# A change to a kernel

A Trainium2 kernel in raw Bass. Each change is traced through the code before it is run; then its result is given, and at the end why.

## The inputs

The reference program's inputs, by name, type and shape:

~~~text
x: float32 [6250, 256]
src: int32 [200000]
dst: int32 [200000]
L0_gnn_Wv: float32 [256, 256]
L0_gnn_bv: float32 [256]
L0_gnn_wq: float32 [256]
L0_gnn_bq: float32 []
L0_gnn_wk: float32 [256]
L0_gnn_bk: float32 []
L1_gnn_W1: float32 [256, 256]
L1_gnn_W2: float32 [256, 256]
L1_gnn_b: float32 [256]
~~~

## The kernel

This version passes the check below. Parts that the changes do not touch are left out, as marked.

~~~python
import concourse.bass as bass
from concourse import mybir
from contextlib import ExitStack
N, D, E = 6250, 256, 200000
P = 125
NB = N // P
T = 34
TC = T // 2
WIN = T * 128
RMAX = -(-E // WIN)
TW = 264
ONE, QC, RS = D, D + 1, D
EC = E // P
SPL = 160
NS = E // SPL
HT = EC // NB
BIG = 1e28
NODST = 7000.0
UP = 1
# ... lines 20 to 27 stand in the diff
    tab0 = nc.dram_tensor("tab0", (N, TW), f32).ap()
    tab1 = nc.dram_tensor("tab1", (N, TW), f32).ap()
    x1d = nc.dram_tensor("x1d", (N, D), f32).ap()
    ctx = ExitStack()
    with ctx:
        def sb(name, shape, dt=f32):
            return ctx.enter_context(nc.sbuf_tensor(name, shape, dt))
        def pb(name, shape, dt=f32):
            return ctx.enter_context(nc.psum_tensor(name, shape, dt))
        def sem(name):
# ... lines 38 to 44 stand in the diff
        oh_lo = oh_lo_m[:].rearrange("p (t s) -> p t s", s=P)
        oh_hi = sb("oh_hi", [P, HT, NB], bf16)
        src_lo = sb("src_lo", [P, EC], u8)
        src_hi = sb("src_hi", [P, EC], u8)
        slot_i = sb("slot_i", [128, 128], i32)
        slot = sb("slot", [128, 128])
        slot_b = sb("slot_b", [128, 128], bf16)
# ... lines 52 to 58 stand in the diff
        first = sb("first", [128, RMAX + 1])
        later = sb("later", [128, RMAX + 1])
        rstep_i = sb("rstep_i", [1, RMAX + 1], i32)
        rstep = sb("rstep", [1, RMAX + 1])
        Wv_s = sb("Wv_s", [128, 2, D])
# ... lines 64 to 70 stand in the diff
        nmr = sb("nmr", [P, NB])
        rstd1 = sb("rstd1", [P, NB])
        nmr1 = sb("nmr1", [P, NB])
        kcol = sb("kcol", [P, NB])
        mcol = sb("mcol", [P, NB])
        outdeg = sb("outdeg", [P, NB])
        sod = sb("sod", [P, NB])
        rso = sb("rso", [P, NB])
        filled = sb("filled", [P, NB])
        stats = sb("stats", [P, NB, 6])
        hn = [sb(f"hn{h}", [P, D]) for h in range(2)]
        hT = [sb(f"hT{h}", [128, 4, P]) for h in range(2)]
        trow = [sb(f"trow{h}", [P, TW]) for h in range(2)]
        junk = sb("junk", [P, D])
        xt = [sb(f"xt{h}", [P, D]) for h in range(2)]
        x1t = [sb(f"x1t{h}", [P, D]) for h in range(2)]
# ... lines 87 to 95 stand in the diff
        chunk_f = sb("chunk_f", [NB + 1, SPL])
        chunk_i = sb("chunk_i", [NB + 1, 1], u32)
        st_row = sb("st_row", [1, NB + 1])
        gap = sb("gap", [1, NB])
        rnd_f = sb("rnd_f", [1, RMAX + 4])
        rnd = sb("rnd", [1, 1], i32)
# ... lines 102 to 105 left out
        dsts = wts[0][0:P, :, :].rearrange("p a b -> p (a b)")[:, EC:2 * EC].bitcast(i32)
# ... lines 107 to 110 left out
        XH = NB // 2
        xs = [rows[h][0:P, :, :].rearrange("p a b -> p (a b)")[:, 0:XH * D]
              .rearrange("p (t d) -> p t d", d=D) for h in range(2)]
        ps_q = pb("ps_q", [128, 512])
        ps_k = pb("ps_k", [128, 512])
        ps_m = pb("ps_m", [128, 512])
        ps_h = pb("ps_h", [128, 512])
        ps_a = [pb(f"ps_a{h}", [128, 512]) for h in range(2)]
        ps_t = pb("ps_t", [128, 4, 128])
        ps_o = pb("ps_o", [128, 512])
        ps_tt = [ps_t[:], ps_o[:].rearrange("p (c n) -> p c n", n=128)]
        names = """edges_in consts_in x_in0 x_in1 xhalf iotas dve_iota pairs_made pairs_out pads_made split_made
# ... lines 123 to 139 stand in the diff
            return col.unsqueeze(1).to_broadcast([col.shape[0], n, w])
        def over_slots(col, n, w):
            return col.unsqueeze(2).to_broadcast([col.shape[0], n, w])
        def settle(eng):
            eng.sem_inc(S["settled"], 1)
# ... lines 145 to 148 left out
        def _(sp):
# ... lines 150 to 152 left out
            for h in range(2):
                sp.dma_start(xs[h], xv[:, h * XH:(h + 1) * XH, :]).then_inc(S[f"x_in{h}"], 16)
            sp.wait_ge(S["split_made"], 1)
            sp.dma_start(splits.rearrange("(p s) -> p s", p=P), spl_s[:]).then_inc(S["split_out"], 16)
            sp.wait_ge(S["split_out"], 16)
            sp.dma_start(spl_b, splits.unsqueeze(0).to_broadcast([NB + 1, NS])).then_inc(S["split_in"], 16)
            sp.wait_ge(S["pairs_made"], 1)
# ... lines 160 to 165 stand in the diff
            sp.dma_start(st_row[:], startd.unsqueeze(0)).then_inc(S["start_in"], 16)
            sp.wait_ge(S["pairs_out"], 32)
            sp.wait_ge(S["windows_made"], 1)
            sp.dma_start(wind, win).then_inc(S["windows_out"], 16)
            with sp.Fori(0, XH) as p:
                for h in range(2):
                    sp.wait_ge(S["h_row"], UP + 2 * p + h + 1)
                    sp.dma_start(tab0[bass.ds((2 * p + h) * P, P), :], trow[h][:]).then_inc(S["pre_tab"], 16)
# ... lines 174 to 189 stand in the diff
            sp.wait_ge(S["f_out0"], 16 + KR * 16)
            sp.wait_ge(S["f_out1"], 16 + KR * 16)
            sp.wait_ge(S["rs_made"], 1)
            with nc.allow_non_contiguous_dma(reason="one column of the table"):
                sp.dma_start(tab1.rearrange("(t p) c -> p t c", p=P)[:, :, RS:RS + 1], rso[:].unsqueeze(2)) \
                    .then_inc(S["rs_out"], 16)
            with sp.Fori(0, R) as r:
# ... lines 197 to 210 stand in the diff
            nc.gpsimd.iota(slot_i[:], [[1, 128]], base=0, channel_multiplier=0).then_inc(S["iotas"], 1)
# ... lines 212 to 218 stand in the diff
            nc.gpsimd.memset(first[:, 1:RMAX + 1], 0.0).then_inc(S["iotas"], 1)
            nc.gpsimd.memset(outdeg[:], 0.0).then_inc(S["iotas"], 1)
            nc.gpsimd.memset(mcol[:], -1e30).then_inc(S["iotas"], 1)
            for h in range(2):
                nc.gpsimd.memset(trow[h][:, D:TW], 0.0).then_inc(S["pool_c"], 1)
                pool.wait_ge(S["pool_c"], h + 1)
                nc.gpsimd.memset(trow[h][:, ONE:ONE + 1], 1.0).then_inc(S["iotas"], 1)
            nc.gpsimd.memset(padi[:, :, 0:1], 0).then_inc(S["pool_c"], 1)
# ... lines 227 to 233 stand in the diff
            nc.gpsimd.tensor_scalar(tmp_hi, tmp_hi, -0.5, None, ALU.add).then_inc(S["pool_c"], 1)
            pool.wait_ge(S["pool_c"], 6)
            nc.gpsimd.tensor_scalar(tmp_hi, tmp_hi, MAGIC, None, ALU.add).then_inc(S["pool_c"], 1)
            pool.wait_ge(S["pool_c"], 7)
            nc.gpsimd.tensor_scalar(tmp_hi, tmp_hi, -MAGIC, None, ALU.add).then_inc(S["pool_c"], 1)
            pool.wait_ge(S["pool_c"], 8)
            nc.gpsimd.tensor_copy(src_hi[:], tmp_hi).then_inc(S["lohi"], 1)
            nc.gpsimd.tensor_scalar(tmp_lo, tmp_hi, -float(P), None, ALU.mult).then_inc(S["lohi"], 1)
# ... lines 242 to 247 left out
            R = rounds(pool)
# ... lines 249 to 266 left out
        def _(dve):
            V = nc.vector
            made = [0, 0]
            def own(ins):
                made[0] += 1
                ins.then_inc(S["dve_c"], 1)
                dve.wait_ge(S["dve_c"], made[1] + made[0])
            dve.wait_ge(S["edges_in"], 32)
# ... lines 275 to 281 stand in the diff
            own(V.tensor_copy(base[:], base_i[:]))
            own(V.tensor_copy(rstep[:], rstep_i[:]))
            V.tensor_scalar(ident[:], slot[:], part[:, 0:1], None, ALU.is_equal).then_inc(S["dve_iota"], 1)
            own(V.tensor_scalar(thr[:], part[:], float(P), None, ALU.mult))
# ... lines 286 to 291 left out
            for h in range(2):
                dve.wait_ge(S[f"x_in{h}"], 16)
                for t in range(XH):
                    last = V.bn_stats(stats[:, h * XH + t, :], xs[h][:, t, :])
# ... lines 296 to 311 left out
            V.tensor_tensor(src_lo[:], tmp_lo, srcs, ALU.add).then_inc(S["lohi"], 1)
# ... lines 313 to 316 left out
            own(V.tensor_scalar(win, win, float(E), None, ALU.min))
            own(V.tensor_tensor(gap[:], st_row[:, 1:NB + 1], st_row[:, 0:NB], ALU.subtract))
            own(V.tensor_reduce(rnd_f[:, 0:1], gap[:], AX.X, ALU.max))
            own(V.tensor_scalar(rnd_f[:, 2:2 + RMAX], rstep[:, 0:RMAX], rnd_f[:, 0:1], None, ALU.is_lt))
            own(V.tensor_reduce(rnd_f[:, 1:2], rnd_f[:, 2:2 + RMAX], AX.X, ALU.add))
            V.tensor_scalar(rnd[:], rnd_f[:, 1:2], 1.0, None, ALU.max).then_inc(S["windows_made"], 1)
            dve.wait_ge(S["consts_in"], 9 * 16)
            made[1], start = made[0], made[0]
            made[0] = 0
            n_own = 3
            with dve.Fori(0, XH) as p:
                for h in range(2):
                    made[0] = 0
                    made[1] = start + (2 * p + h) * n_own
                    t = 2 * p + h
                    dve.wait_ge(S["h_ps"], t + 1)
                    if h == 0:
                        dve.wait_ge(S["pre_tab"], 16 + 32 * p)
                    own(V.tensor_tensor(trow[h][:, 0:D], ps_a[h][0:P, 0:D], bv_s[:], ALU.add))
                    own(V.tensor_tensor_reduce(out=junk[:], in0=trow[h][:, 0:D], in1=wq_s[:], scale=1.0, scalar=0.0,
                                               op0=ALU.mult, op1=ALU.add, accum_out=sm[:, 0:1]))
                    own(V.tensor_tensor_reduce(out=junk[:], in0=trow[h][:, 0:D], in1=wk_s[:], scale=1.0, scalar=0.0,
                                               op0=ALU.mult, op1=ALU.add, accum_out=sm[:, 1:2]))
                    V.tensor_scalar(kcol[:, bass.ds(t, 1)], sm[:, 1:2], bqk[:, 1:2], None, ALU.add)
# ... lines 341 to 441 stand in the diff
                    k = j + R * XH
                    for h in range(2):
                        i, b = 2 * j + h, 2 * p + h
                        col = bass.ds(b, 1)
                        made[0], made[1] = 0, start0 + n_pre + i * n_own
# ... lines 447 to 453 left out
                        dve.wait_ge(S[f"used{h}1"], UP + k)
                        own(V.tensor_tensor(w[:], over_tiles(slot[:, 0:P], T, P), over_slots(ndl[h][:], T, P), ALU.is_equal))
                        for c in range(2):
                            part_ = w[:, c * TC:(c + 1) * TC, :]
                            dve.wait_ge(S[f"got{h}{c}"], TC * 16 * (k + 1))
                            V.tensor_tensor(part_, part_,
# ... lines 460 to 468 stand in the diff
                        V.scalar_tensor_tensor(out=F[h][:], in0=av, scalar=rso[:, col], in1=F[h][:],
                                               op0=ALU.mult, op1=ALU.mult).then_inc(S["up_made"], 1)
                        dve.wait_ge(S["o_ps"], i + 1)
                        dve.wait_ge(S[f"y_out{h}"], 16 + 16 * j)
                        own(V.scalar_tensor_tensor(out=y[h][:], in0=ps_o[0:P, 0:D], scalar=filled[:, col], in1=b1_s[:],
                                                   op0=ALU.mult, op1=ALU.add))
                        dve.sem_inc(S["o_read"], 1)
# ... lines 476 to 488 left out
        def _(act):
            A = nc.scalar
            for w_s, w_d in ((Wv_s, Wv), (W1_s, W1), (W2_s, W2)):
                act.dma_start(w_s[:], w_d.rearrange("(c p) n -> p c n", p=128)).then_inc(S["consts_in"], 16)
            for r_s, r_d in ((bv_s, bv), (wq_s, wq), (wk_s, wk), (b1_s, b1)):
                act.dma_start(r_s[:], r_d.unsqueeze(0).to_broadcast([P, D])).then_inc(S["consts_in"], 16)
            for c, s_d in enumerate((bq, bk)):
                act.dma_start(bqk[:, c:c + 1], s_d.unsqueeze(0).to_broadcast([P, 1])).then_inc(S["consts_in"], 16)
            for n, name in enumerate(stores):
                act.dma_start(primed[:, n:n + 1], bq.unsqueeze(0)).then_inc(S[name], 16)
# ... lines 499 to 541 stand in the diff
                with act.Fori(0, XH) as p:
                    j = r * XH + p
                    for h in range(2):
                        i, b = 2 * j + h, 2 * p + h
                        col = bass.ds(b, 1)
                        act.wait_ge(S[f"x1_in{h}"], 16 * (j + 1))
                        act.wait_ge(S["upT_made"], UP + i)
                        A.activation(F[h][:], xt[h][:], ACT.Relu, bias=nmr1[:, col],
# ... lines 550 to 555 stand in the diff
                        act.dma_start(out[bass.ds(b * P, P), :], y[h][:]).then_inc(S[f"y_out{h}"], 16)
        @block.tensor
        def _(pe):
            TE = nc.tensor
            for name in counters:
# ... lines 561 to 582 stand in the diff
                for c in range(2):
                    pe.wait_ge(S[f"w_made{h}{c}"], UP + k + 1)
                    for t in range(c * TC, (c + 1) * TC):
                        last = TE.matmul(ps_a[h][0:P, 0:width], wts[h][:, t, :], rows[h][:, t, 0:width],
                                         start=(t == 0), stop=(t == T - 1))
                    last.then_inc(S[f"used{h}{c}"], 1)
            with pe.Fori(0, R) as r:
                with pe.Fori(0, XH) as p:
# ... lines 591 to 603 stand in the diff
                        for t in range(HT):
                            last = TE.matmul(ps_h[0:P, 0:NB], oh_lo[:, t, :], oh_hi[:, t, :], start=(t == 0), stop=(t == HT - 1))
                        last.then_inc(S["hist_ps"], 1)
            with pe.Fori(0, R) as r:
                with pe.Fori(0, XH) as p:
# ... lines 609 to 644 left out
~~~

## The check

Each version is built for the chip and then run in the instruction-level simulator with its race detector on. The run must end, and the outputs must be finite and agree with the reference within bounds. A version can fail by a data race, a semaphore race, a deadlock, NaN or inf, wrong values, a read of memory that it has not written, or a refusal by the build. The simulator fills memory that was never written with NaN and refuses most reads of bytes that still belong to an earlier tile.

## Change 1, to the kernel above

~~~diff
--- before.py
+++ after.py
@@ -20,8 +20,11 @@
 MAGIC = 12582912.0
 def gnn(nc, x, src, dst, Wv, bv, wq, bq, wk, bk, W1, W2, b1, out):
     f32, bf16, i32, u32, u8 = mybir.dt.float32, mybir.dt.bfloat16, mybir.dt.int32, mybir.dt.uint32, mybir.dt.uint8
+    i16 = mybir.dt.int16
     ALU, ACT, AX = mybir.AluOpType, mybir.ActivationFunctionType, mybir.AxisListType
     edges = nc.dram_tensor("edges", (E + WIN, 2), i32).ap()
+    dst16 = nc.dram_tensor("dst16", (E + WIN,), i16).ap()
+    accd = nc.dram_tensor("accd", (N, D + 1), f32).ap()
     splits = nc.dram_tensor("splits", (NS,), f32).ap()
     startd = nc.dram_tensor("startd", (NB + 1,), f32).ap()
     wind = nc.dram_tensor("wind", (1, RMAX * NB), i32).ap()
@@ -38,7 +41,17 @@
             return ctx.enter_context(nc.semaphore(name))
         rows = [sb(f"rows{h}", [128, T, TW]) for h in range(2)]
         wts = [sb(f"wts{h}", [128, T, P]) for h in range(2)]
-        acc = sb("acc", [P, NB, D + 1])
+        acc_old = [sb(f"acc_old{h}", [P, D + 1]) for h in range(2)]
+        acc_new = [sb(f"acc_new{h}", [P, D + 1]) for h in range(2)]
+        dT = [sb(f"dT{h}", [P, WIN], i16) for h in range(2)]
+        node_i = sb("node_i", [P, NB], i32)
+        node = sb("node", [P, NB])
+        k3 = sb("k3", [P, NB, 3], bf16)
+        k_rest = sb("k_rest", [P, NB])
+        m3 = sb("m3", [P, 3], bf16)
+        ew = [sb(f"ew{h}", [128, 6, T]) for h in range(2)]
+        d16 = sb("d16", [P, EC], i16)
+        pad16 = sb("pad16", [128, T], i16)
         edge = [sb(f"edge{h}", [128, T, 2], i32) for h in range(2)]
         ndl = [sb(f"ndl{h}", [128, T]) for h in range(2)]
         oh_lo_m = sb("oh_lo_m", [P, HT * P], bf16)
@@ -52,7 +65,6 @@
         part_i = sb("part_i", [128, 1], i32)
         part = sb("part", [128, 1])
         ident = sb("ident", [128, 128])
-        ones = sb("ones", [128, 128])
         base_i = sb("base_i", [128, NB], i32)
         base = sb("base", [128, NB])
         thr = sb("thr", [128, 1])
@@ -64,7 +76,7 @@
         W1_s = sb("W1_s", [128, 2, D])
         W2_s = sb("W2_s", [128, 2, D])
         bv_s, wq_s, wk_s, b1_s = (sb(n, [P, D]) for n in ("bv_s", "wq_s", "wk_s", "b1_s"))
-        primed = sb("primed", [1, 8])
+        primed = sb("primed", [1, 12])
         bqk = sb("bqk", [P, 2])
         mv = sb("mv", [P, NB, 2])
         rstd = sb("rstd", [P, NB])
@@ -87,9 +99,10 @@
         U, F = x1t, hn
         y = [sb(f"y{h}", [P, D]) for h in range(2)]
         qm = sb("qm", [128, 3, P])
-        dk = sb("dk", [P, P])
-        dm = sb("dm", [P, P])
-        sm = sb("sm", [P, 12])
+        sc = sb("sc", [P, 8])
+        corr = [sb(f"corr{h}", [P, 2]) for h in range(2)]
+        sf = sb("sf", [P, 6])
+        sm = sb("sm", [P, 4])
         spl_s = sb("spl_s", [P, EC // SPL])
         cnt = sb("cnt", [NB + 1, 6])
         chunk = sb("chunk", [NB + 1, SPL], i32)
@@ -123,17 +136,17 @@
             split_out split_in chunk_at chunk_in start_made start_out start_in windows_made windows_out lohi
             pre_std pre_rstd pre_scaled hn_made hn_T hT_made h_ps h_row pre_tab
             edge_in0 edge_in1 ndl_made0 ndl_made1 sq_made0 sq_made1 got00 got01 got10 got11
-            used00 used01 used10 used11 half_max qT_made dk_made dm_made kb_made mb_made
-            e_made0 e_made1 w_made00 w_made01 w_made10 w_made11 corr_in corr_made acc_made0 acc_made1
+            used00 used01 used10 used11 half_max qT_made m3_made ke_made me_made ohT_made dst16_out zero_out dT_in0 dT_in1 acc_in0 acc_in1 acc_out0 acc_out1 acc_made0 acc_made1 lw_made w_read k3_made dve_f
+            e_made0 e_made1 w_made00 w_made01 w_made10 w_made11 corr_in corr_made
             oh_made hist_ps hist_made x_in_l0 x_in_l1 x1_made0 x1_made1 std1_in std1_made
             scaled1 f_made0 f_made1 f_out0 f_out1 x1_out0 x1_out1 deg_made sod_made rs_made rs_out
             eq_made x1_in0 x1_in1 f2_made0 f2_made1 up_made upT_made upT_copied o_ps o_read ss_made norm_made
             y_out0 y_out1 y_made0 y_made1 settled dve_c pool_c""".split()
         S = {n: sem(n) for n in names}
         counters = """used00 used01 used10 used11 ndl_made0 ndl_made1 x1_made0 x1_made1 f_made0 f_made1
-            hist_ps hist_made e_made0 e_made1 y_made0 y_made1 upT_made upT_copied o_read hT_made h_row
-            w_made00 w_made01 w_made10 w_made11""".split()
-        stores = "x1_out0 x1_out1 f_out0 f_out1 y_out0 y_out1 pre_tab".split()
+            hist_ps hist_made y_made0 y_made1 upT_made upT_copied o_read hT_made h_row
+            w_made00 w_made01 w_made10 w_made11 acc_made0 acc_made1 me_made""".split()
+        stores = "x1_out0 x1_out1 f_out0 f_out1 y_out0 y_out1 pre_tab acc_out0 acc_out1".split()
         def flat(t):
             return t.rearrange("p a b -> p (a b)")
         def over_tiles(col, n, w):
@@ -160,6 +173,11 @@
             sp.dma_start(edges[0:E, :].rearrange("(p e) c -> p e c", p=P), pairs).then_inc(S["pairs_out"], 16)
             sp.wait_ge(S["pads_made"], 1)
             sp.dma_start(edges[E:E + WIN, :].rearrange("(p e) c -> p e c", p=128), padi[:]).then_inc(S["pairs_out"], 16)
+            sp.wait_ge(S["split_made"], 2)
+            sp.dma_start(dst16[0:E].rearrange("(p e) -> p e", p=P), d16[:]).then_inc(S["dst16_out"], 16)
+            sp.dma_start(dst16[E:E + WIN].rearrange("(p e) -> p e", p=128), pad16[:]).then_inc(S["dst16_out"], 16)
+            sp.dma_start(accd.rearrange("(t p) c -> p t c", p=P), over_tiles(acc_new[0][:], NB, D + 1)) \
+                .then_inc(S["zero_out"], 16)
             sp.wait_ge(S["start_made"], 1)
             sp.dma_start(startd.unsqueeze(1), cnt[:, 4:5]).then_inc(S["start_out"], 16)
             sp.wait_ge(S["start_out"], 16)
@@ -174,16 +192,29 @@
             sp.wait_ge(S["windows_out"], 16)
             R = rounds(sp)
             sp.wait_ge(S["pre_tab"], 16 + 16 * NB)
+            sp.wait_ge(S["dst16_out"], 32)
+            sp.wait_ge(S["zero_out"], 16)
+            def window(r, b, k, h):
+                e0 = sp.value_load(wind[0:1, bass.ds(r * NB + b, 1)], min_val=0, max_val=E)
+                sp.wait_ge(S[f"w_made{h}1"], UP + k)
+                sp.dma_start(edge[h][:], edges[bass.ds(e0, WIN), :].rearrange("(p e) c -> p e c", p=128)) \
+                    .then_inc(S[f"edge_in{h}"], 16)
+                return e0
+            def sums_so_far(b, k, h):
+                sp.wait_ge(S[f"acc_made{h}"], UP + k)
+                settle(sp)
+                sp.wait_ge(S[f"acc_out{h}"], 16 + 16 * k)
+                sp.dma_start(acc_old[h][:], accd[bass.ds(b * P, P), :]).then_inc(S[f"acc_in{h}"], 16)
             with sp.Fori(0, R) as r:
                 with sp.Fori(0, XH) as p:
                     k = r * XH + p
                     for h in range(2):
-                        e0 = sp.value_load(wind[0:1, bass.ds(r * NB + 2 * p + h, 1)], min_val=0, max_val=E)
-                        sp.wait_ge(S[f"w_made{h}1"], UP + k)
-                        sp.dma_start(edge[h][:], edges[bass.ds(e0, WIN), :].rearrange("(p e) c -> p e c", p=128)) \
-                            .then_inc(S[f"edge_in{h}"], 16)
+                        e0 = window(r, 2 * p + h, k, h)
+                        sp.dma_start(dT[h][:], dst16[bass.ds(e0, WIN)].unsqueeze(0).to_broadcast([P, WIN])) \
+                            .then_inc(S[f"dT_in{h}"], 16)
                         sp.wait_ge(S[f"x1_made{h}"], UP + k)
                         sp.dma_start(xt[h][:], x[bass.ds((2 * p + h) * P, P), :]).then_inc(S[f"x_in_l{h}"], 16)
+                        sums_so_far(2 * p + h, k, h)
             KR = R * XH
             for h in range(2):
                 sp.wait_ge(S[f"x1_out{h}"], 16 + KR * 16)
@@ -197,14 +228,13 @@
                 with sp.Fori(0, XH) as p:
                     k = r * XH + p + KR
                     for h in range(2):
-                        e0 = sp.value_load(wind[0:1, bass.ds(r * NB + 2 * p + h, 1)], min_val=0, max_val=E)
-                        sp.wait_ge(S[f"w_made{h}1"], UP + k)
-                        sp.dma_start(edge[h][:], edges[bass.ds(e0, WIN), :].rearrange("(p e) c -> p e c", p=128)) \
-                            .then_inc(S[f"edge_in{h}"], 16)
+                        window(r, 2 * p + h, k, h)
                         sp.wait_ge(S[f"y_made{h}"], UP + r * XH + p)
                         sp.dma_start(xt[h][:], x1d[bass.ds((2 * p + h) * P, P), :]).then_inc(S[f"x1_in{h}"], 16)
+                        sums_so_far(2 * p + h, k, h)
             for h in range(2):
                 sp.wait_ge(S[f"y_out{h}"], 16 + KR * 16)
+                sp.wait_ge(S[f"acc_out{h}"], 16 + 2 * KR * 16)
             settle(sp)
         @block.gpsimd
         def _(pool):
@@ -212,7 +242,8 @@
             nc.gpsimd.iota(part_i[:], [[0, 1]], base=0, channel_multiplier=1).then_inc(S["iotas"], 1)
             nc.gpsimd.iota(base_i[:], [[P, NB]], base=0, channel_multiplier=0).then_inc(S["iotas"], 1)
             nc.gpsimd.iota(rstep_i[:], [[WIN, RMAX + 1]], base=0, channel_multiplier=0).then_inc(S["iotas"], 1)
-            nc.gpsimd.memset(ones[:], 1.0).then_inc(S["iotas"], 1)
+            nc.gpsimd.memset(acc_new[0][:], 0.0).then_inc(S["iotas"], 1)
+            nc.gpsimd.iota(node_i[:], [[P, NB]], base=0, channel_multiplier=1).then_inc(S["iotas"], 1)
             nc.gpsimd.memset(later[:, 0:1], 0.0).then_inc(S["iotas"], 1)
             nc.gpsimd.memset(later[:, 1:RMAX + 1], 1.0).then_inc(S["iotas"], 1)
             nc.gpsimd.memset(first[:, 0:1], 1.0).then_inc(S["iotas"], 1)
@@ -227,7 +258,7 @@
             nc.gpsimd.memset(padi[:, :, 1:2].bitcast(f32), NODST).then_inc(S["pool_c"], 1)
             pool.wait_ge(S["pool_c"], 4)
             pool.sem_inc(S["pads_made"], 1)
-            nc.gpsimd.memset(acc[:], 0.0).then_inc(S["iotas"], 1)
+            nc.gpsimd.memset(pad16[:], NODST).then_inc(S["iotas"], 1)
             pool.wait_ge(S["edges_in"], 32)
             nc.gpsimd.tensor_scalar(tmp_hi, srcs, 0.5, 1.0 / P, ALU.add, ALU.mult).then_inc(S["pool_c"], 1)
             pool.wait_ge(S["pool_c"], 5)
@@ -275,7 +306,9 @@
             own(V.tensor_copy(pairs[:, :, 1:2].bitcast(f32), dsts.unsqueeze(2)))
             V.tensor_copy(spl_s[:], pairs[:, 0:EC:SPL, 1:2].bitcast(f32).rearrange("p e c -> p (e c)")).then_inc(S["split_made"], 1)
             V.tensor_copy(pairs[:, :, 0:1], srcs.unsqueeze(2)).then_inc(S["pairs_made"], 1)
-            dve.wait_ge(S["iotas"], 14)
+            dve.wait_ge(S["iotas"], 15)
+            V.tensor_copy(d16[:], dsts).then_inc(S["split_made"], 1)
+            own(V.tensor_copy(node[:], node_i[:]))
             own(V.tensor_copy(slot[:], slot_i[:]))
             own(V.tensor_copy(slot_b[:], slot_i[:]))
             own(V.tensor_copy(part[:], part_i[:]))
@@ -341,101 +374,129 @@
                     V.tensor_scalar(trow[h][:, QC:QC + 1], sm[:, 0:1], bqk[:, 0:1], None, ALU.add).then_inc(S["h_row"], 1)
                     assert made[0] == n_own
             dve.wait_ge(S["lohi"], 3)
+            made[0], made[1] = 0, start + NB * n_own
+            own(V.tensor_copy(k3[:, :, 0], kcol[:]))
+            own(V.tensor_tensor(k_rest[:], kcol[:], k3[:, :, 0], ALU.subtract))
+            own(V.tensor_copy(k3[:, :, 1], k_rest[:]))
+            own(V.tensor_tensor(k_rest[:], k_rest[:], k3[:, :, 1], ALU.subtract))
+            V.tensor_copy(k3[:, :, 2], k_rest[:]).then_inc(S["k3_made"], 1)
             R = rounds(dve)
-            start += NB * n_own
-            n_own = 19
+            start += NB * n_own + 4
+            n_own, n_fin = 17, 7
+            finished = [0, 0]
+            def own_f(ins):
+                finished[0] += 1
+                ins.then_inc(S["dve_f"], 1)
+                dve.wait_ge(S["dve_f"], finished[1] + finished[0])
+            def weigh(b, k, h):
+                i, col = 2 * k + h, bass.ds(b, 1)
+                made[0], made[1] = 0, start + i * n_own
+                w, e = wts[h], ew[h]
+                q = rows[h][:, :, QC:QC + 1].rearrange("p t c -> p (t c)")
+                dve.wait_ge(S[f"edge_in{h}"], 16 * (k + 1))
+                V.tensor_scalar(ndl[h][:].unsqueeze(2), edge[h][:, :, 1:2].bitcast(f32), -1.0, base[:, col],
+                                ALU.mult, ALU.add).then_inc(S[f"ndl_made{h}"], 1)
+                dve.wait_ge(S[f"dT_in{h}"], 16 * (k + 1))
+                V.tensor_scalar(dT[h][:].bitcast(bf16), dT[h][:], node[:, col], None, ALU.is_equal) \
+                    .then_inc(S["ohT_made"], 1)
+                for c in range(2):
+                    part_ = w[:, c * TC:(c + 1) * TC, :]
+                    if c == 0:
+                        dve.wait_ge(S[f"sq_made{h}"], k + 1)
+                    dve.wait_ge(S[f"got{h}{c}"], TC * 16 * (k + 1))
+                    own(V.scalar_tensor_tensor(
+                        out=part_, in0=part_, scalar=-BIG,
+                        in1=rows[h][:, c * TC:(c + 1) * TC, QC:QC + 1].to_broadcast([128, TC, P]),
+                        op0=ALU.mult, op1=ALU.add))
+                    own(V.tensor_reduce(qm[:, c, :], part_.rearrange("p t s -> p s t"), AX.X, ALU.max))
+                V.tensor_tensor(qm[:, 2, :], qm[:, 0, :], qm[:, 1, :], ALU.max).then_inc(S["half_max"], 1)
+                dve.wait_ge(S["ke_made"], i + 1)
+                own(V.tensor_reduce(e[:, 0, :], ps_k[:, 0:3 * T].rearrange("p (t c) -> p t c", c=3), AX.X, ALU.add))
+                own(V.tensor_tensor(e[:, 1, :], e[:, 0, :], q, ALU.add))
+                own(V.scalar_tensor_tensor(out=e[:, 2, :], in0=e[:, 1, :], scalar=0.2, in1=e[:, 1, :],
+                                           op0=ALU.mult, op1=ALU.max))
+                own(V.tensor_tensor(e[:, 3, :], e[:, 2, :], q, ALU.subtract))
+                dve.wait_ge(S["qT_made"], i + 1)
+                own(V.tensor_reduce(sc[:, 0:1], ps_q[0:P, 0:128], AX.X, ALU.max))
+                own(V.tensor_tensor(sc[:, 1:2], sc[:, 0:1], kcol[:, col], ALU.add))
+                own(V.scalar_tensor_tensor(out=sc[:, 2:3], in0=sc[:, 1:2], scalar=0.2, in1=sc[:, 1:2],
+                                           op0=ALU.mult, op1=ALU.max))
+                own(V.tensor_tensor(sc[:, 3:4], sc[:, 2:3], mcol[:, col], ALU.max))
+                own(V.tensor_copy(m3[:, 0:1], sc[:, 3:4]))
+                own(V.tensor_tensor(sc[:, 4:5], sc[:, 3:4], m3[:, 0:1], ALU.subtract))
+                own(V.tensor_copy(m3[:, 1:2], sc[:, 4:5]))
+                own(V.tensor_tensor(sc[:, 5:6], sc[:, 4:5], m3[:, 1:2], ALU.subtract))
+                V.tensor_copy(m3[:, 2:3], sc[:, 5:6]).then_inc(S["m3_made"], 1)
+                V.tensor_tensor(corr[h][:, 0:1], mcol[:, col], sc[:, 3:4], ALU.subtract).then_inc(S["corr_in"], 1)
+                dve.wait_ge(S["corr_in"], i + 1)
+                own(V.tensor_tensor(mcol[:, col], sc[:, 3:4], sc[:, 3:4], ALU.max))
+                dve.wait_ge(S["me_made"], UP + i + 1)
+                V.tensor_reduce(e[:, 4, :], ps_m[:, 0:3 * T].rearrange("p (t c) -> p t c", c=3), AX.X, ALU.add) \
+                    .then_inc(S["w_read"], 1)
+                dve.wait_ge(S["w_read"], i + 1)
+                V.tensor_tensor(e[:, 5, :], e[:, 3, :], e[:, 4, :], ALU.subtract).then_inc(S["lw_made"], 1)
+                assert made[0] == n_own, made[0]
+            def finish(r, b, k, h):
+                i, col = 2 * k + h, bass.ds(b, 1)
+                finished[0], finished[1] = 0, i * n_fin
+                dve.wait_ge(S["hist_ps"], UP + i)
+                cols = bass.ds(b * HT, HT)
+                V.tensor_tensor(oh_lo, over_tiles(slot_b[0:P, 0:P], HT, P),
+                                over_slots(src_lo[:, cols], HT, P), ALU.is_equal).then_inc(S["oh_made"], 1)
+                V.tensor_tensor(oh_hi[:], over_tiles(slot_b[0:P, 0:NB], HT, NB),
+                                over_slots(src_hi[:, cols], HT, NB), ALU.is_equal).then_inc(S["oh_made"], 1)
+                dve.wait_ge(S["corr_made"], i + 1)
+                dve.wait_ge(S[f"used{h}1"], UP + k + 1)
+                dve.wait_ge(S[f"acc_in{h}"], 16 * (k + 1))
+                dve.wait_ge(S[f"acc_out{h}"], 16 + 16 * k)
+                V.scalar_tensor_tensor(out=acc_new[h][:], in0=acc_old[h][:], scalar=corr[h][:, 1:2],
+                                       in1=ps_a[h][0:P, 0:D + 1], op0=ALU.mult, op1=ALU.add) \
+                    .then_inc(S[f"acc_made{h}"], 1)
+                dve.wait_ge(S[f"acc_made{h}"], UP + k + 1)
+                own_f(V.tensor_scalar(sf[:, 0:1], acc_new[h][:, D:D + 1], 1e-30, None, ALU.max))
+                own_f(V.tensor_scalar(filled[:, col], acc_new[h][:, D:D + 1], 0.0, None, ALU.is_gt))
+                own_f(V.reciprocal(sf[:, 1:2], sf[:, 0:1]))
+                dve.wait_ge(S[f"x_in_l{h}"], 16 * (k + 1))
+                dve.wait_ge(S[f"x1_out{h}"], 16 + 16 * k)
+                dve.wait_ge(S[f"f_made{h}"], UP + k)
+                own_f(V.scalar_tensor_tensor(out=x1t[h][:], in0=acc_new[h][:, 0:D], scalar=sf[:, 1:2],
+                                             in1=xt[h][:], op0=ALU.mult, op1=ALU.add))
+                dve.sem_inc(S[f"x1_made{h}"], 1)
+                own_f(V.bn_stats(stats[:, 0, :], x1t[h][:]))
+                settle(dve)
+                own_f(V.bn_aggr(mv[:, 0, :], stats[:, 0, :]))
+                V.tensor_scalar(sf[:, 2:3], mv[:, 0, 1:2], 1e-5, None, ALU.add).then_inc(S["std1_in"], 1)
+                dve.wait_ge(S["hist_ps"], UP + i + 1)
+                V.scalar_tensor_tensor(out=outdeg[:], in0=ps_h[0:P, 0:NB], scalar=first[0:P, bass.ds(r, 1)],
+                                       in1=outdeg[:], op0=ALU.mult, op1=ALU.add).then_inc(S["hist_made"], 1)
+                dve.wait_ge(S["hist_made"], UP + i + 1)
+                dve.wait_ge(S["std1_made"], i + 1)
+                own_f(V.reciprocal(rstd1[:, col], sf[:, 3:4]))
+                V.scalar_tensor_tensor(out=nmr1[:, col], in0=mv[:, 0, 0:1], scalar=-1.0, in1=rstd1[:, col],
+                                       op0=ALU.mult, op1=ALU.mult).then_inc(S["scaled1"], 1)
+                dve.wait_ge(S["scaled1"], i + 1)
+                assert finished[0] == n_fin, finished[0]
             with dve.Fori(0, R) as r:
-                with dve.Fori(0, XH) as p:
+                weigh(0, r * XH, 0)
+                with dve.Fori(0, XH - 1) as p:
                     k = r * XH + p
-                    for h in range(2):
-                        i, b = 2 * k + h, 2 * p + h
-                        col = bass.ds(b, 1)
-                        made[0], made[1] = 0, start + i * n_own
-                        w = wts[h]
-                        dve.wait_ge(S[f"edge_in{h}"], 16 * (k + 1))
-                        V.tensor_scalar(ndl[h][:].unsqueeze(2), edge[h][:, :, 1:2].bitcast(f32), -1.0, base[:, col],
-                                        ALU.mult, ALU.add).then_inc(S[f"ndl_made{h}"], 1)
-                        V.tensor_scalar(dk[:], ident[0:P, 0:P], kcol[:, col], None, ALU.mult).then_inc(S["dk_made"], 1)
-                        for c in range(2):
-                            part_ = w[:, c * TC:(c + 1) * TC, :]
-                            if c == 0:
-                                dve.wait_ge(S[f"sq_made{h}"], k + 1)
-                            dve.wait_ge(S[f"got{h}{c}"], TC * 16 * (k + 1))
-                            own(V.scalar_tensor_tensor(
-                                out=part_, in0=part_, scalar=-BIG,
-                                in1=rows[h][:, c * TC:(c + 1) * TC, QC:QC + 1].to_broadcast([128, TC, P]),
-                                op0=ALU.mult, op1=ALU.add))
-                            own(V.tensor_reduce(qm[:, c, :], part_.rearrange("p t s -> p s t"), AX.X, ALU.max))
-                        V.tensor_tensor(qm[:, 2, :], qm[:, 0, :], qm[:, 1, :], ALU.max).then_inc(S["half_max"], 1)
-                        dve.wait_ge(S["qT_made"], i + 1)
-                        own(V.tensor_reduce(sm[:, 2:3], ps_q[0:P, 0:128], AX.X, ALU.max))
-                        own(V.tensor_tensor(sm[:, 3:4], sm[:, 2:3], kcol[:, col], ALU.add))
-                        own(V.scalar_tensor_tensor(out=sm[:, 4:5], in0=sm[:, 3:4], scalar=0.2, in1=sm[:, 3:4],
-                                                   op0=ALU.mult, op1=ALU.max))
-                        own(V.tensor_tensor(sm[:, 5:6], sm[:, 4:5], mcol[:, col], ALU.max))
-                        V.tensor_scalar(dm[:], ident[0:P, 0:P], sm[:, 5:6], None, ALU.mult).then_inc(S["dm_made"], 1)
-                        V.tensor_tensor(sm[:, 6:7], mcol[:, col], sm[:, 5:6], ALU.subtract).then_inc(S["corr_in"], 1)
-                        dve.wait_ge(S["corr_in"], i + 1)
-                        own(V.tensor_tensor(mcol[:, col], sm[:, 5:6], sm[:, 5:6], ALU.max))
-                        dve.wait_ge(S["kb_made"], i + 1)
-                        for c in range(2):
-                            part_ = w[:, c * TC:(c + 1) * TC, :]
-                            own(V.tensor_tensor(part_, part_, over_tiles(ps_k[:, 0:P], TC, P), ALU.add))
-                            own(V.scalar_tensor_tensor(out=part_, in0=part_, scalar=0.2, in1=part_,
-                                                       op0=ALU.mult, op1=ALU.max))
-                            if c == 0:
-                                dve.wait_ge(S["mb_made"], i + 1)
-                            V.tensor_tensor(part_, part_, over_tiles(ps_m[:, 0:P], TC, P),
-                                            ALU.subtract).then_inc(S[f"e_made{c}"], 1)
-                        dve.wait_ge(S["hist_ps"], UP + i)
-                        cols = bass.ds(b * HT, HT)
-                        V.tensor_tensor(oh_lo, over_tiles(slot_b[0:P, 0:P], HT, P),
-                                        over_slots(src_lo[:, cols], HT, P), ALU.is_equal).then_inc(S["oh_made"], 1)
-                        V.tensor_tensor(oh_hi[:], over_tiles(slot_b[0:P, 0:NB], HT, NB),
-                                        over_slots(src_hi[:, cols], HT, NB), ALU.is_equal).then_inc(S["oh_made"], 1)
-                        dve.wait_ge(S["corr_made"], i + 1)
-                        dve.wait_ge(S[f"used{h}1"], UP + k + 1)
-                        own(V.scalar_tensor_tensor(out=acc[:, col, :].rearrange("p a d -> p (a d)"),
-                                                   in0=acc[:, col, :].rearrange("p a d -> p (a d)"),
-                                                   scalar=sm[:, 7:8], in1=ps_a[h][0:P, 0:D + 1],
-                                                   op0=ALU.mult, op1=ALU.add))
-                        own(V.tensor_scalar(sm[:, 8:9], acc[:, col, D:D + 1].rearrange("p a d -> p (a d)"), 1e-30, None, ALU.max))
-                        own(V.reciprocal(sm[:, 8:9], sm[:, 8:9]))
-                        dve.wait_ge(S[f"x_in_l{h}"], 16 * (k + 1))
-                        dve.wait_ge(S[f"x1_out{h}"], 16 + 16 * k)
-                        dve.wait_ge(S[f"f_made{h}"], UP + k)
-                        made[0] += 1
-                        V.scalar_tensor_tensor(out=x1t[h][:], in0=acc[:, col, 0:D].rearrange("p a d -> p (a d)"),
-                                               scalar=sm[:, 8:9], in1=xt[h][:],
-                                               op0=ALU.mult, op1=ALU.add).then_inc(S["dve_c"], 1)
-                        dve.wait_ge(S["dve_c"], made[1] + made[0])
-                        dve.sem_inc(S[f"x1_made{h}"], 1)
-                        made[0] += 1
-                        V.bn_stats(stats[:, 0, :], x1t[h][:]).then_inc(S["dve_c"], 1)
-                        dve.wait_ge(S["dve_c"], made[1] + made[0])
-                        settle(dve)
-                        own(V.bn_aggr(mv[:, 0, :], stats[:, 0, :]))
-                        V.tensor_scalar(sm[:, 9:10], mv[:, 0, 1:2], 1e-5, None, ALU.add).then_inc(S["std1_in"], 1)
-                        dve.wait_ge(S["std1_made"], i + 1)
-                        V.reciprocal(rstd1[:, col], sm[:, 10:11]).then_inc(S["scaled1"], 1)
-                        dve.wait_ge(S["scaled1"], 2 * i + 1)
-                        V.scalar_tensor_tensor(out=nmr1[:, col], in0=mv[:, 0, 0:1], scalar=-1.0, in1=rstd1[:, col],
-                                               op0=ALU.mult, op1=ALU.mult).then_inc(S["scaled1"], 1)
-                        dve.wait_ge(S["hist_ps"], UP + i + 1)
-                        V.scalar_tensor_tensor(out=outdeg[:], in0=ps_h[0:P, 0:NB], scalar=first[0:P, bass.ds(r, 1)],
-                                               in1=outdeg[:], op0=ALU.mult, op1=ALU.add).then_inc(S["hist_made"], 1)
-                        assert made[0] == n_own, made[0]
+                    weigh(2 * p + 1, k, 1)
+                    finish(r, 2 * p, k, 0)
+                    weigh(2 * p + 2, k + 1, 0)
+                    finish(r, 2 * p + 1, k, 1)
+                weigh(NB - 1, r * XH + XH - 1, 1)
+                finish(r, NB - 2, r * XH + XH - 1, 0)
+                finish(r, NB - 1, r * XH + XH - 1, 1)
             steps0 = R * NB
             dve.wait_ge(S["hist_made"], UP + steps0)
             start0 = start + steps0 * n_own
             made[0], made[1] = 0, start0
             V.tensor_scalar(outdeg[:], outdeg[:], 1.0, None, ALU.max).then_inc(S["deg_made"], 1)
-            own(V.tensor_scalar(filled[:].unsqueeze(2), acc[:, :, D:D + 1], 0.0, None, ALU.is_gt))
             dve.wait_ge(S["sod_made"], 1)
             V.reciprocal(rso[:], sod[:]).then_inc(S["rs_made"], 1)
             dve.wait_ge(S["rs_made"], 1)
             n_pre = made[0]
-            n_own = 8
+            n_own = 7
             with dve.Fori(0, R) as r:
                 with dve.Fori(0, XH) as p:
                     j = r * XH + p
@@ -460,9 +521,13 @@
                                             rows[h][:, c * TC:(c + 1) * TC, RS:RS + 1].to_broadcast([128, TC, P]),
                                             ALU.mult).then_inc(S[f"w_made{h}{c}"], 1)
                         dve.wait_ge(S[f"used{h}1"], UP + k + 1)
-                        av = acc[:, col, 0:D].rearrange("p a d -> p (a d)")
-                        own(V.scalar_tensor_tensor(out=av, in0=av, scalar=later[0:P, bass.ds(r, 1)],
-                                                   in1=ps_a[h][0:P, 0:D], op0=ALU.mult, op1=ALU.add))
+                        av = acc_new[h][:, 0:D]
+                        dve.wait_ge(S[f"acc_in{h}"], 16 * (k + 1))
+                        dve.wait_ge(S[f"acc_out{h}"], 16 + 16 * k)
+                        V.scalar_tensor_tensor(out=av, in0=acc_old[h][:, 0:D], scalar=later[0:P, bass.ds(r, 1)],
+                                               in1=ps_a[h][0:P, 0:D], op0=ALU.mult, op1=ALU.add) \
+                            .then_inc(S[f"acc_made{h}"], 1)
+                        dve.wait_ge(S[f"acc_made{h}"], UP + k + 1)
                         dve.wait_ge(S[f"f2_made{h}"], j + 1)
                         V.scalar_tensor_tensor(out=U[h][:], in0=av, scalar=rso[:, col], in1=F[h][:],
                                                op0=ALU.mult, op1=ALU.add).then_inc(S["up_made"], 1)
@@ -499,43 +564,59 @@
             act.wait_ge(S["pre_std"], 1)
             A.activation(rstd[:], nmr[:], ACT.Sqrt).then_inc(S["pre_rstd"], 1)
             act.wait_ge(S["pre_scaled"], 1)
-            for t in range(NB):
-                h = t % 2
+            def normalized(t):
                 if t >= 2:
                     act.wait_ge(S["hn_T"], t - 1)
-                A.activation(hn[h][:], xs[t // XH][:, t % XH, :], ACT.Relu, bias=nmr[:, t:t + 1],
+                A.activation(hn[t % 2][:], xs[t // XH][:, t % XH, :], ACT.Relu, bias=nmr[:, t:t + 1],
                              scale=rstd[:, t:t + 1]).then_inc(S["hn_made"], 1)
+            normalized(0)
+            for t in range(NB):
+                if t + 1 < NB:
+                    normalized(t + 1)
                 act.wait_ge(S["hn_T"], t + 1)
-                A.activation(hT[h][:, 0:2, :], ps_tt[h][:, 0:2, 0:P], ACT.Copy).then_inc(S["hT_made"], 1)
+                if t >= 2:
+                    act.wait_ge(S["h_ps"], t - 1)
+                A.activation(hT[t % 2][:, 0:2, :], ps_tt[t % 2][:, 0:2, 0:P], ACT.Copy).then_inc(S["hT_made"], 1)
             act.wait_ge(S["windows_out"], 16)
             R = rounds(act)
+            def weights(b, k, h):
+                i = 2 * k + h
+                act.wait_ge(S[f"ndl_made{h}"], UP + k + 1)
+                act.wait_ge(S[f"used{h}1"], UP + k)
+                for t in range(T):
+                    last = A.activation(wts[h][:, t, :], slot[:, 0:P], ACT.Square, bias=ndl[h][:, t:t + 1])
+                last.then_inc(S[f"sq_made{h}"], 1)
+                act.wait_ge(S["corr_in"], i + 1)
+                A.activation(corr[h][:, 1:2], corr[h][:, 0:1], ACT.Exp).then_inc(S["corr_made"], 1)
+                act.wait_ge(S["lw_made"], i + 1)
+                for t in range(T):
+                    last = A.activation(wts[h][:, t, :], wts[h][:, t, :], ACT.Exp, bias=ew[h][:, 5, t:t + 1])
+                    if t % TC == TC - 1:
+                        last.then_inc(S[f"w_made{h}{t // TC}"], 1)
+            def normalize(b, k, h):
+                i, col = 2 * k + h, bass.ds(b, 1)
+                act.wait_ge(S["std1_in"], i + 1)
+                A.activation(sf[:, 3:4], sf[:, 2:3], ACT.Sqrt).then_inc(S["std1_made"], 1)
+                act.wait_ge(S["scaled1"], i + 1)
+                act.wait_ge(S[f"f_out{h}"], 16 + 16 * k)
+                A.activation(trow[h][:, 0:D], x1t[h][:], ACT.Relu, bias=nmr1[:, col],
+                             scale=rstd1[:, col]).then_inc(S[f"f_made{h}"], 1)
+                rows_of = bass.ds(b * P, P)
+                act.dma_start(accd[rows_of, :], acc_new[h][:]).then_inc(S[f"acc_out{h}"], 16)
+                act.dma_start(x1d[rows_of, :], x1t[h][:]).then_inc(S[f"x1_out{h}"], 16)
+                act.wait_ge(S[f"f_made{h}"], UP + k + 1)
+                act.dma_start(tab1[rows_of, :], trow[h][:]).then_inc(S[f"f_out{h}"], 16)
             with act.Fori(0, R) as r:
-                with act.Fori(0, XH) as p:
+                weights(0, r * XH, 0)
+                with act.Fori(0, XH - 1) as p:
                     k = r * XH + p
-                    for h in range(2):
-                        i, b = 2 * k + h, 2 * p + h
-                        col = bass.ds(b, 1)
-                        act.wait_ge(S[f"ndl_made{h}"], UP + k + 1)
-                        act.wait_ge(S[f"used{h}1"], UP + k)
-                        for t in range(T):
-                            last = A.activation(wts[h][:, t, :], slot[:, 0:P], ACT.Square, bias=ndl[h][:, t:t + 1])
-                        last.then_inc(S[f"sq_made{h}"], 1)
-                        act.wait_ge(S["corr_in"], i + 1)
-                        A.activation(sm[:, 7:8], sm[:, 6:7], ACT.Exp).then_inc(S["corr_made"], 1)
-                        for c in range(2):
-                            act.wait_ge(S[f"e_made{c}"], UP + i + 1)
-                            part_ = wts[h][:, c * TC:(c + 1) * TC, :]
-                            A.activation(part_, part_, ACT.Exp).then_inc(S[f"w_made{h}{c}"], 1)
-                        act.wait_ge(S["std1_in"], i + 1)
-                        A.activation(sm[:, 10:11], sm[:, 9:10], ACT.Sqrt).then_inc(S["std1_made"], 1)
-                        act.wait_ge(S["scaled1"], 2 * i + 2)
-                        act.wait_ge(S[f"f_out{h}"], 16 + 16 * k)
-                        A.activation(trow[h][:, 0:D], x1t[h][:], ACT.Relu, bias=nmr1[:, col],
-                                     scale=rstd1[:, col]).then_inc(S[f"f_made{h}"], 1)
-                        rows_of = bass.ds(b * P, P)
-                        act.dma_start(x1d[rows_of, :], x1t[h][:]).then_inc(S[f"x1_out{h}"], 16)
-                        act.wait_ge(S[f"f_made{h}"], UP + k + 1)
-                        act.dma_start(tab1[rows_of, :], trow[h][:]).then_inc(S[f"f_out{h}"], 16)
+                    weights(2 * p + 1, k, 1)
+                    normalize(2 * p, k, 0)
+                    weights(2 * p + 2, k + 1, 0)
+                    normalize(2 * p + 1, k, 1)
+                weights(NB - 1, r * XH + XH - 1, 1)
+                normalize(NB - 2, r * XH + XH - 1, 0)
+                normalize(NB - 1, r * XH + XH - 1, 1)
             act.wait_ge(S["deg_made"], 1)
             A.activation(sod[:], outdeg[:], ACT.Sqrt).then_inc(S["sod_made"], 1)
             with act.Fori(0, R) as r:
@@ -550,6 +631,8 @@
                                      scale=rstd1[:, col]).then_inc(S[f"f2_made{h}"], 1)
                         act.wait_ge(S["upT_made"], UP + i + 1)
                         A.activation(hT[h][:], ps_t[:, :, 0:P], ACT.Copy).then_inc(S["upT_copied"], 1)
+                        act.wait_ge(S[f"acc_made{h}"], UP + j + R * XH + 1)
+                        act.dma_start(accd[bass.ds(b * P, P), :], acc_new[h][:]).then_inc(S[f"acc_out{h}"], 16)
                         act.wait_ge(S["ss_made"], i + 1)
                         A.activation(sm[:, 2:3], sm[:, 0:1], ACT.Sqrt).then_inc(S["norm_made"], 1)
                         act.wait_ge(S[f"y_made{h}"], UP + j + 1)
@@ -561,22 +644,32 @@
                 pe.sem_inc(S[name], UP)
             pe.wait_ge(S["dve_iota"], 1)
             pe.wait_ge(S["consts_in"], 9 * 16)
-            with pe.Fori(0, XH) as p:
-                for h in range(2):
-                    t = 2 * p + h
-                    pe.wait_ge(S["hn_made"], t + 1)
-                    if h == 0:
-                        pe.wait_ge(S["hT_made"], UP + 2 * p)
-                    for c in range(2):
-                        last = TE.transpose(ps_tt[h][:, c, 0:P], hn[h][:, c * 128:(c + 1) * 128], ident[0:P, 0:P])
-                    last.then_inc(S["hn_T"], 1)
-                    pe.wait_ge(S["hT_made"], UP + t + 1)
-                    if h == 0:
-                        pe.wait_ge(S["h_row"], UP + 2 * p)
-                    for c in range(2):
-                        last = TE.matmul(ps_a[h][0:P, 0:D], hT[h][:, c, :], Wv_s[:, c, :], start=(c == 0), stop=(c == 1))
-                    last.then_inc(S["h_ps"], 1)
+            def turn(t, h, before):
+                pe.wait_ge(S["hn_made"], t + 1)
+                pe.wait_ge(S["hT_made"], before)
+                for c in range(2):
+                    last = TE.transpose(ps_tt[h][:, c, 0:P], hn[h][:, c * 128:(c + 1) * 128], ident[0:P, 0:P])
+                last.then_inc(S["hn_T"], 1)
+            def project(t, h):
+                pe.wait_ge(S["hT_made"], UP + t + 1)
+                if h == 1 or isinstance(t, int):
+                    pe.wait_ge(S["h_row"], max(1, t) if isinstance(t, int) else t)
+                else:
+                    pe.wait_ge(S["h_row"], t)
+                for c in range(2):
+                    last = TE.matmul(ps_a[h][0:P, 0:D], hT[h][:, c, :], Wv_s[:, c, :], start=(c == 0), stop=(c == 1))
+                last.then_inc(S["h_ps"], 1)
+            turn(0, 0, UP)
+            turn(1, 1, UP)
+            project(0, 0)
+            with pe.Fori(0, XH - 1) as p:
+                turn(2 * p + 2, 0, UP + 2 * p + 1)
+                project(2 * p + 1, 1)
+                turn(2 * p + 3, 1, UP + 2 * p + 2)
+                project(2 * p + 2, 0)
+            project(NB - 1, 1)
             pe.wait_ge(S["windows_made"], 1)
+            pe.wait_ge(S["k3_made"], 1)
             pe.wait_ge(S["h_row"], UP + NB)
             R = rounds(pe)
             def sums(h, k, width):
@@ -591,13 +684,19 @@
                     k = r * XH + p
                     for h in range(2):
                         i = 2 * k + h
-                        pe.wait_ge(S["dk_made"], i + 1)
-                        pe.wait_ge(S["e_made1"], UP + i)
-                        TE.matmul(ps_k[:, 0:P], ones[0:P, :], dk[:], start=True, stop=True).then_inc(S["kb_made"], 1)
+                        one_hots = dT[h][:].bitcast(bf16).rearrange("s (e t) -> s t e", t=T)
+                        pe.wait_ge(S["ohT_made"], i + 1)
+                        pe.wait_ge(S["me_made"], UP + i)
+                        for t in range(T):
+                            last = TE.matmul(ps_k[:, 3 * t:3 * t + 3], one_hots[:, t, :], k3[:, bass.ds(2 * p + h, 1), :]
+                                             .rearrange("s a c -> s (a c)"), start=True, stop=True)
+                        last.then_inc(S["ke_made"], 1)
                         pe.wait_ge(S["half_max"], i + 1)
                         TE.transpose(ps_q[0:P, 0:128], qm[:, 2, :], ident[:]).then_inc(S["qT_made"], 1)
-                        pe.wait_ge(S["dm_made"], i + 1)
-                        TE.matmul(ps_m[:, 0:P], ones[0:P, :], dm[:], start=True, stop=True).then_inc(S["mb_made"], 1)
+                        pe.wait_ge(S["m3_made"], i + 1)
+                        for t in range(T):
+                            last = TE.matmul(ps_m[:, 3 * t:3 * t + 3], one_hots[:, t, :], m3[:], start=True, stop=True)
+                        last.then_inc(S["me_made"], 1)
                         sums(h, k, D + 1)
                         pe.wait_ge(S["oh_made"], 2 * i + 2)
                         pe.wait_ge(S["hist_made"], UP + i)
~~~

### Trace

1. Hunks in order.
- Names: `i16`, DRAM `dst16` (E+WIN) and `accd` (N, D+1).
- SBUF: `acc` becomes `acc_old`/`acc_new` pairs; new `dT`, `node`, `k3`, `m3`, `ew`, `d16`, `pad16`; `ones`, `dk`, `dm` go; `sm` shrinks to 4 columns, with `sc`, `sf`, `corr` beside it; `primed` has 12 columns.
- Semaphores: new names, `counters` and `stores` edited.
- SP: stores `dst16`, zeroes `accd`, loads `dT` and `acc_old` for each block.
- Pool: memsets and iotas change.
- DVE: `weigh` and `finish` are split and software-pipelined.
- Second stage: `accd` replaces `acc`.
- ACT: prologue pipelined, `weights`/`normalize` split.
- PE: `turn`/`project` pipelined; ke and me matmuls on ps_k and ps_m replace the two broadcasts.

2. Space and operands. `acc` was 50*257*4 = 51400 bytes per partition; the two `dT` take 2*4352*2 = 17408 and the accumulator pairs 4*257*4 = 4112, so SBUF shrinks. In ke, the one-hot slice is [125, 128] bf16 and `k3` is [125, 3] bf16. The output is [128, 3] fp32 at columns 3t to 3t+2, and 3*34 = 102 columns fit one bank. Each matmul has `start=True`, which by the Trainium skill's PSUM page clears bits and not data, so neighbouring columns keep their values. Legal.

3. Does `iotas >= 15` match? slot, part, base, rstep give 4; `acc_new[0]` and `node_i` bring 6; later and first bring 10; outdeg and mcol 12; two trow 14; `pad16` 15. The count agrees. `d16` follows that wait and raises `split_made` to 2, so SP's `split_made, 2` also covers the memsets of `acc_new[0]` and `pad16` before it stores from them.

4. Prologue. `turn(t)` overwrites ps_tt[t%2], so it needs the copy of t-2, which is `hT_made >= UP + t - 1`. The loop passes `UP + 2p + 1` for t = 2p+2 and `UP + 2p + 2` for t = 2p+3, which match. `project(t)` needs DVE's read of ps_a for t-2, which is `h_row >= UP + t - 1 = t`; it waits for t. For t = 49 the wait is 49. ACT's copy of t waits `h_ps >= t - 1`, so project(t-2) has read hT[t%2]. Can this stall? PE runs turn0, turn1, project0, turn2, project1; ACT runs normalized0, normalized1, copy0, normalized2, copy1. Each wait between these two is met by an instruction earlier on the other queue, and the `h_row` waits of `project` are met by DVE's `trow` writes of earlier blocks. The prologue ends.

5. Own counters. `weigh` has 4 owned operations in the halves, 4 on `e`, 8 on `sc`/`m3` and 1 on `mcol`: 17 = `n_own`. `finish` has 3, then x1t, bn_stats, bn_aggr and the reciprocal: 7 = `n_fin`. The k3 block has 4, matching `start += NB * n_own + 4`.

6. Sums through DRAM. For h = 0, k = 0, SP waits `acc_made0 >= 1` (PE's UP) and `acc_out0 >= 16` (the priming store), after `zero_out >= 16`. At k = 1 it waits `acc_out0 >= 32`, which is the store from block 0's `normalize`. DVE waits `acc_out0 >= 16 + 16k` before it rewrites `acc_new`. One DMA at a time is in flight on each of these semaphores. Closed by those lines.

7. dT reuse. SP's `window` for the next k of the same h waits `w_made{h}1 >= UP + k`. ACT's Exp that raises it follows `lw_made`, DVE's reduce and PE's `me_made`, so the one-hots have been read.

8. Does the new DVE order suit PE's order? DVE in round 0 runs `weigh(0, ...)`, then at p = 0 `weigh(1, ...)`, `finish(0)`, `weigh(2, ...)`, `finish(1)`. PE keeps one step per i: ke, qT, me, `sums`, then `pe.wait_ge(S["oh_made"], 2 * i + 2)` and the histogram matmuls.

9. By hand, i = 0. DVE raises `ohT_made` to 1; PE's ke raises `ke_made` to 1; DVE raises `half_max`, PE `qT_made`, DVE `m3_made` to 1, PE `me_made` to UP+1. DVE raises `lw_made` to 1 and leaves `weigh`. ACT's Exp raises `w_made00` and `w_made01`, so PE's `sums(0, 0, 257)` runs and `used01` rises. PE then waits `oh_made >= 2`.

10. Who raises `oh_made`? The printed increments are the two `.then_inc(S["oh_made"], 1)` in `finish`. The old code placed them in block i's own trip, before block i+1 began. `finish` for block 0 now comes after `weigh` for block 1.

11. DVE in `weigh(1, 0, 1)`, i = 1. It raises `ndl_made1` and sets `ohT_made` to 2. ACT's Square and the gathers supply `sq_made1` and `got10`/`got11`, and `half_max` becomes 2. DVE then stops at `dve.wait_ge(S["ke_made"], i + 1)`, which is `ke_made >= 2`. The second ke is in PE's trip i = 1, after the `oh_made >= 2` at which PE stands.

12. Could anything break the cycle? The hunk has no ke for i = 1 ahead of the histogram of i = 0; the wait on `oh_made` is an unchanged context line straight after `sums(h, k, D + 1)`. `oh_made` is not in `counters`, so PE gives it no starting credit. PE's wait stands on its own instruction stream, and the LDWEIGHTS pull-ahead that the Trainium skill describes cannot carry a later matmul, which increments in program order, past it. ACT in `weights(1)` waits for `corr_in >= 2`, which DVE raises later still, and SP waits on `x1_made0`, which `finish` must raise. The cycle is DVE on `ke_made`, PE on `oh_made`, DVE.

13. Remaining places. The second stage stores `accd` after `acc_made` at UP + j + R*XH + 1, and its loads wait in the same way; the owned count of 7 cannot be checked because part of that loop is left out. This stage is never reached.

14. Weighing. Steps 2 to 7 close. The cycle in steps 8 to 12 depends on no timing: it is met in the first trip of the first round on every schedule, before any second-stage instruction. The forecast is a hang with DVE at `ke_made >= 2` and PE at `oh_made >= 2`.

Verdict before the run: it deadlocks (chance of passing: 3 in 100).

### Result

The version failed with a data race.

~~~text
RaceCondition: Single-core race (core 0)
READ(kcol) without proper synchronization with prior op WRITE(kcol) which is DVE instruction #483, but this READ is only synchronized with DVE instructions through #482.
Prior Instruction I-1125 : DVE TensorScalarPtr out=[dt.float32@kcol_set:R[DVE_tmp_1123][[50, 125], [1, 1]]] in=[dt.float32@sm_set+1:[[4, 125], [1, 1]], dt.float32@bqk_set+1:[[2, 125], [1, 1]]] op0=AluOpType.add reverse0=False op1=AluOpType.bypass reverse1=False apply_transpose=False is_tensor_scalar_addr=False is_scalar_tensor_tensor=False is_tensor_tensor_scan=False negate_second_output=False 
Current Instruction I-1130 : DVE TensorCopy wait:S[lohi]>=3 out=[dt.bfloat16@k3_set:[[150, 125], [3, 50]]] in=[dt.float32@kcol_set:[[50, 125], [1, 50]]]  update:S[dve_c]++1
~~~

## Trying a fix

The message names DVE instruction #483, the last trip's write of `kcol[:, bass.ds(t, 1)]`, and says that the new `own(V.tensor_copy(k3[:, :, 0], kcol[:]))`, I-1130, is synchronized only through #482. That `kcol` write has no increment; the `trow` write behind it raises `h_row`, and I-1130 waits for `lohi` alone. Change 1 added this early read. `h_row` reaches `UP + NB` only with the last `trow` write, so waiting for that count covers all `kcol` writes without altering any `dve_c` count. The run stopped before the cycle of steps 8 to 12, which the printed lines still hold: `weigh` of block 1 needs `ke_made` at 2 while PE needs `oh_made` at 2. The one-hot writes therefore move from `finish` to the end of `weigh`.

~~~diff
--- before.py
+++ after.py
@@ -375,4 +375,5 @@
                     assert made[0] == n_own
             dve.wait_ge(S["lohi"], 3)
+            dve.wait_ge(S["h_row"], UP + NB)
             made[0], made[1] = 0, start + NB * n_own
             own(V.tensor_copy(k3[:, :, 0], kcol[:]))
@@ -436,8 +437,4 @@
                 dve.wait_ge(S["w_read"], i + 1)
                 V.tensor_tensor(e[:, 5, :], e[:, 3, :], e[:, 4, :], ALU.subtract).then_inc(S["lw_made"], 1)
-                assert made[0] == n_own, made[0]
-            def finish(r, b, k, h):
-                i, col = 2 * k + h, bass.ds(b, 1)
-                finished[0], finished[1] = 0, i * n_fin
                 dve.wait_ge(S["hist_ps"], UP + i)
                 cols = bass.ds(b * HT, HT)
@@ -446,4 +443,8 @@
                 V.tensor_tensor(oh_hi[:], over_tiles(slot_b[0:P, 0:NB], HT, NB),
                                 over_slots(src_hi[:, cols], HT, NB), ALU.is_equal).then_inc(S["oh_made"], 1)
+                assert made[0] == n_own, made[0]
+            def finish(r, b, k, h):
+                i, col = 2 * k + h, bass.ds(b, 1)
+                finished[0], finished[1] = 0, i * n_fin
                 dve.wait_ge(S["corr_made"], i + 1)
                 dve.wait_ge(S[f"used{h}1"], UP + k + 1)
~~~

The wait for 51 on `h_row` orders every `kcol` write before the `k3` reads. With `oh_made` raised in `weigh`, PE can finish histogram i before ke i+1, because `finish` of i-1 precedes `weigh` of i+1, and `hist_made` still guards `ps_h`. The owned counts stay 17 and 7. What remains is risk from another fault in the pipelined stage or in left-out lines, neither of which the first run reached. Chance of passing: 70 in 100.

The patched version passed the check.

The pass confirms the added wait and the move of the one-hot writes together, not on a chip; no run tested the move alone, nor showed the hang. The first run did pass through some left-out lines, among them those that DVE runs before the `kcol` loop. The patch cures the race: the wait on `h_row` covers the `kcol` writes. It gives up only the chance to start the `k3` copies before the last `trow` write completes; `weigh` still runs ahead of `finish`. Owning the `kcol` write, with `n_own` at 4, would also do for the race.

## Why change 1 failed

The rule, from the message, is that DVE program order alone does not order a read after a write; a wait or an explicit drain must cover the write's completion.

Before the change, the first `kcol` reads came after `edge_in`. SP loads the edges only after `pre_tab >= 16 + 16 * NB`, whose stores wait on `h_row`, raised by DVE after `kcol`.

On a chip harm is unlikely, not run: the Trainium skill's VectorE page says DRAIN does not protect this pattern, but one intervening DVE op removed the measured staleness, and the `trow` write intervenes.

The trace in hindsight. Step 5 went wrong. It took up the new block only as a count, "The k3 block has 4, matching `start += NB * n_own + 4`", and never asked what orders its first read. The printed loop showed that `n_own = 3` counts only the owned operations before the `kcol` write. Step 14's "Steps 2 to 7 close" was therefore false, and its ranking missed a fault met before `weigh` begins.

The cycle of steps 8 to 12 does follow from the code, but no run reached it: the race stopped the first version, and the patched version lacks the cycle, since both `oh_made` writes stand at the end of `weigh`.

To carry over. When a change adds a VectorE read, after a loop or elsewhere, find for each operand the last write on the same engine and a wait or an explicit drain that covers that write's completion; matching the owned-operation counts does not show that every write is among them.
